# A change to a kernel

A Trainium2 kernel in raw Bass. Each change is traced through the code before it is run; then its result is given, and at the end why.

## The inputs

The reference program's inputs, by name, type and shape:

~~~text
L0_attn_x: float32 [4, 512, 128]
L0_attn_Wq: float32 [128, 1024]
L0_attn_Wk: float32 [128, 1024]
L0_attn_Wv: float32 [128, 1024]
L0_attn_Wo: float32 [1024, 128]
L0_attn_bo: float32 [128]
L0_ffn_gate_w: float32 [128, 8]
L0_ffn_gate_b: float32 [8]
L0_ffn_W1: float32 [8, 128, 512]
L0_ffn_b1: float32 [8, 512]
L0_ffn_W2: float32 [8, 512, 128]
L0_ffn_b2: float32 [8, 128]
L0_c: float32 [4, 128]
L0_wmod: float32 [128, 768]
L1_attn_Wq: float32 [128, 128]
L1_attn_bq: float32 [128]
L1_attn_Wkd: float32 [128, 64]
L1_attn_bkd: float32 [64]
L1_attn_Wku: float32 [32, 256]
L1_attn_bku: float32 [256]
L1_attn_Wo: float32 [128, 128]
L1_attn_bo: float32 [128]
L1_ffn_gate_w: float32 [8, 128]
L1_ffn_w1: float32 [8, 448, 128]
L1_ffn_w2: float32 [8, 128, 448]
L1_ffn_w3: float32 [8, 448, 128]
L1_c: float32 [4, 128]
L1_wmod: float32 [128, 768]
L2_attn_norm_w: float32 [128]
L2_attn_W_in: float32 [128, 192]
L2_attn_b_in: float32 [192]
L2_attn_W_x: float32 [64, 64]
L2_attn_b_x: float32 [64]
L2_attn_W_dt: float32 [64, 64]
L2_attn_b_dt: float32 [64]
L2_attn_W_out: float32 [64, 128]
L2_attn_b_out: float32 [128]
L2_ffn_gate_w: float32 [15, 128]
L2_ffn_fc1_w: float32 [15, 256, 128]
L2_ffn_fc1_b: float32 [15, 256]
L2_ffn_geglu_mult: float32 [15, 128]
L2_ffn_fc2_w: float32 [15, 128, 128]
L2_ffn_fc2_b: float32 [15, 128]
L2_ffn_s_fc1_w: float32 [512, 128]
L2_ffn_s_fc1_b: float32 [512]
L2_ffn_s_geglu_mult: float32 [256]
L2_ffn_s_fc2_w: float32 [128, 256]
L2_ffn_s_fc2_b: float32 [128]
L2_c: float32 [4, 128]
L2_wmod: float32 [128, 768]
L3_attn_Wq: float32 [128, 1024]
L3_attn_Wk: float32 [128, 1024]
L3_attn_Wv: float32 [128, 1024]
L3_attn_Wo: float32 [1024, 128]
L3_attn_bo: float32 [128]
L3_ffn_rms_w: float32 [128]
L3_ffn_gate_w: float32 [64, 128]
L3_ffn_w13: float32 [64, 128, 128]
L3_ffn_w2: float32 [64, 64, 128]
L3_ffn_sw_gate: float32 [128, 64]
L3_ffn_sw_up: float32 [128, 64]
L3_ffn_sw_down: float32 [64, 128]
L3_c: float32 [4, 128]
L3_wmod: float32 [128, 768]
~~~

## The kernel

This version passes the check below. Parts that the changes do not touch are left out, as marked.

~~~python
from contextlib import ExitStack, contextmanager
import concourse.bass as bass
from concourse import mybir
import numpy as np
ALU = mybir.AluOpType
ACT = mybir.ActivationFunctionType
F32 = mybir.dt.float32
F32R = mybir.dt.float32r
BF16 = mybir.dt.bfloat16
I32 = mybir.dt.int32
U32 = mybir.dt.uint32
AX_X = mybir.AxisListType.X
P = 128
B = 4
S = 512
Q = S // P
NT = B * Q
T = B * S
# ... lines 19 to 27 left out
        self.sem = sem
        self.base = 0
# ... lines 30 to 36 left out
def signal(core, name):
    if name not in core.signals:
        core.signals[name] = Signal(core.ctx.enter_context(core.nc.semaphore(name)))
    return core.signals[name]
def stage_ends(core, **totals):
    for name, total in totals.items():
        core.signals[name].base += total
def three_passes(pe, out, w_hi, w_lo, a_hi, a_lo, start=True):
    pe.matmul(out, w_hi, a_hi, start=start, stop=False, skip_group_check=True)
    pe.matmul(out, w_hi, a_lo, start=False, stop=False, skip_group_check=True)
    return pe.matmul(out, w_lo, a_hi, start=False, stop=True, skip_group_check=True)
def setup(core, x, ct, wmod):
    nc = core.nc
    sb = lambda name, shape, dt=F32: core.ctx.enter_context(nc.sbuf_tensor(name, shape, dt))
    core.x = sb("x_tok", [P, NT, P])
    core.h = sb("h_feat", [P, T])
    core.ident = sb("ident", [P, P])
    core.ident_bf = sb("ident_bf", [P, P], BF16)
    core.mask = sb("causal_mask", [P, P], BF16)
    core.gate_f = sb("gate_feat", [P, 2, LAYERS, B])
    core.own_tile = sb("own_tile", [P, S])
    core.ones = sb("ones", [P, P])
    core.ones_r = sb("ones_r", [P, P], F32R)
    core.shift = sb("shift", [P, LAYERS, 2, B])
    core.scale = sb("scale", [P, LAYERS, 2, B])
    core.gate = sb("gate", [P, LAYERS, 2, B, P])
    core.g_rows = nc.dram_tensor("g_rows", [17, T], F32).ap()
    core.zeros = sb("zeros", [P, 1024])
    core.slots_in = nc.dram_tensor("slots_in", [L3_SLOTS, P], F32).ap()
    core.slots_out = nc.dram_tensor("slots_out", [L3_SLOTS, P], F32).ap()
# ... lines 67 to 69 left out
    (loaded, consts, silu_c, mod_psum, mod_free, gate_step, gate_psum, by_act, by_dve) = (signal(core, n) for n in (
        "loaded", "consts", "silu_c", "mod_psum", "mod_free", "gate_step", "gate_psum", "gate_by_act", "gate_by_dve"))
    rows = [(l, k) for l in range(LAYERS) for k in range(2)]
    with ExitStack() as ctx:
        tmp = lambda name, shape, dt=F32: ctx.enter_context(nc.sbuf_tensor(name, shape, dt))
# ... lines 75 to 81 left out
        with nc.Block() as block:
            @block.sync
            def _(sp):
# ... lines 85 to 88 left out
                for k in range(ZERO_FILLS):
                    part = L3_SLOTS // ZERO_FILLS
                    sp.dma_start(core.slots_in[k * part:(k + 1) * part, :].rearrange("(p r) d -> p (r d)", p=P),
                                 core.zeros[:]).then_inc(zeroed.sem, 16)
                sp.wait_ge(*x_loaded(16))
            @block.gpsimd
            def _(pool):
                pool.memset(core.zeros[:], 0.0).then_inc(consts.sem, 1)
# ... lines 97 to 102 left out
                pool.affine_select(out=core.own_tile[:], in_=core.own_tile[:], compare_op=ALU.not_equal, fill=1.0,
                                   base=0, pattern=[[-1, Q], [0, P]], channel_multiplier=1).then_inc(consts.sem, 1)
                for m in (core.ident, core.ident_bf):
                    pool.affine_select(out=m[:], in_=m[:], compare_op=ALU.not_equal, fill=1.0, base=0,
                                       pattern=[[-1, P]], channel_multiplier=1).then_inc(consts.sem, 1)
                pool.affine_select(out=core.mask[:], in_=core.mask[:], compare_op=ALU.is_ge, fill=NEG, base=0,
                                   pattern=[[-1, P]], channel_multiplier=1).then_inc(consts.sem, 1)
            @block.scalar
            def _(act):
                act.wait_ge(*loaded(32))
                act.activation(sc[:], c_sb[:], ACT.Silu).then_inc(silu_c.sem, 1)
                for n, (l, k) in enumerate(rows):
                    if n % 2:
                        act.wait_ge(*gate_psum(n + 1))
                        act.copy(core.gate[:, l, k], gate_ps[:, n % 4]).then_inc(by_act.sem, 1)
# ... lines 118 to 136 left out
            def _(dve):
# ... lines 138 to 148 left out
                for half in range(2):
                    dve.tensor_copy(core.shift[:, :, half, :], mod_ps[:, 2 + 2 * half]).then_inc(mod_free.sem, 1)
# ... lines 151 to 156 left out
    stage_ends(core, loaded=32, x_loaded=16, consts=CONSTS, silu_c=1, mod_psum=1, mod_free=4, gate_step=4,
               gate_psum=2 * LAYERS, gate_by_act=LAYERS, gate_by_dve=LAYERS)
def layer_norm(core, layer, half):
# ... lines 160 to 163 left out
    with ExitStack() as ctx:
        tmp = lambda name, shape, dt=F32: ctx.enter_context(nc.sbuf_tensor(f"{name}_{layer}{half}", shape, dt))
# ... lines 166 to 176 left out
        with nc.Block() as block:
# ... lines 178 to 210 left out
            def _(act):
# ... lines 212 to 220 left out
                def modulate(b):
                    act.wait_ge(*tr(b + 1))
                    act.activation(core.h[:, b * S:(b + 1) * S], ps[:, b % 2, :], ACT.Identity,
                                   bias=core.shift[:, layer, half, b:b + 1],
                                   scale=core.scale[:, layer, half, b:b + 1]).then_inc(done.sem, 1)
# ... lines 226 to 243 left out
    stage_ends(core, ln_stats=B, ln_aggr=B, ln_var=B, ln_std=B, ln_rstd=B, ln_shift=B, ln_normed_dve=B,
# ... lines 245 to 247 left out
def values(core, name, source, w, bias, width):
    nc = core.nc
    loaded, vps, va, vd, v_ones = (signal(core, n) for n in ("loaded", "v_psum", "v_by_act", "v_by_dve", "v_ones"))
    w_cleared = signal(core, "w_cleared")
# ... lines 252 to 257 left out
    with ExitStack() as ctx:
        w_sb = ctx.enter_context(nc.sbuf_tensor(f"wv_{name}", [P, width], F32))
# ... lines 260 to 305 left out
    stage_ends(core, loaded=16 if bias is None else 32, v_psum=len(jobs), v_by_act=len(jobs) // 2,
             v_by_dve=len(jobs) // 2, v_ones=2,
             w_cleared=0 if bias is None else 1)
def values_by_parts(core, name, w, width):
    nc = core.nc
    loaded, vps, va, vd, w_high, w_split, h_high, h_split = (signal(core, n) for n in (
# ... lines 312 to 314 left out
    with ExitStack() as ctx:
        tmp = lambda n, dt=F32: ctx.enter_context(nc.sbuf_tensor(f"{n}_{name}", [P, width], dt))
        w_sb, w_hi, w_lo = tmp("wv"), tmp("wv_high", F32R), tmp("wv_low", F32R)
# ... lines 318 to 321 left out
        with nc.Block() as block:
# ... lines 323 to 326 left out
            def _(pe):
                for n, (t, c) in enumerate(jobs):
                    if t == 0:
                        pe.wait_ge(*w_split(c + 1))
# ... lines 331 to 335 left out
                    three_passes(pe, ps[:, n % 4, :], core.h_hi[:, at], core.h_lo[:, at], w_hi[:, columns(c)],
                                 w_lo[:, columns(c)]).then_inc(vps.sem, 1)
            @block.scalar
            def _(act):
                def high(b):
                    act.copy(core.h_hi[:, tokens(b)], core.h[:, tokens(b)]).then_inc(h_high.sem, 1)
                high(0)
                act.wait_ge(*loaded(16))
                for c in range(width // C):
                    act.copy(w_hi[:, columns(c)], w_sb[:, columns(c)]).then_inc(w_high.sem, 1)
                for n, (t, c) in enumerate(jobs):
                    if t % Q == 0 and c == 0 and t // Q + 1 < B:
                        high(t // Q + 1)
                    if n % 2:
                        act.wait_ge(*vps(n + 1))
                        act.copy(v[:, t, columns(c)], bank(n)).then_inc(va.sem, 1)
            @block.vector
            def _(dve):
# ... lines 354 to 358 left out
                for c in range(width // C):
                    dve.wait_ge(*w_high(c + 1))
                    dve.tensor_tensor(w_lo[:, columns(c)], w_sb[:, columns(c)], w_hi[:, columns(c)].bitcast(F32),
                                      ALU.subtract).then_inc(w_split.sem, 1)
                for n, (t, c) in enumerate(jobs):
                    if t % Q == 0 and c == 0 and t // Q + 1 < B:
                        low(t // Q + 1)
                    if n % 2 == 0:
                        dve.wait_ge(*vps(n + 1))
                        dve.tensor_copy(v[:, t, columns(c)], bank(n)).then_inc(vd.sem, 1)
    stage_ends(core, loaded=16, v_psum=len(jobs), v_by_act=len(jobs) // 2, v_by_dve=len(jobs) // 2,
               w1_high=width // C, w1_split=width // C, h_high=B, h_split=B)
def wide_attention(core, layer, causal, wq, wk, wo, bo):
    nc = core.nc
    G, DV, SCALE = 8, 64, 64 ** -0.5
# ... lines 374 to 386 stand in the diff
        psum = lambda name, shape: ctx.enter_context(nc.psum_tensor(f"{name}_{layer}", shape, F32))
        wq_s, wk_s = tmp("wq_slot", [P, 2, P]), tmp("wk_slot", [P, 2, P])
        w_hi, w_lo = tmp("w_high", [P, 2, 2, P], F32R), tmp("w_low", [P, 2, 2, P], F32R)
        wo_sb, bo_sb, bog = tmp("wo_sb", [P, G, P]), tmp("bo_sb", [P, P]), tmp("bo_gated", [P, P])
        q_st, q_b = tmp("q_parts", [P, QR, S], F32R), tmp("q_parts_b", [P, QR, S], F32R)
        k_a, k_b = tmp("k_parts_a", [P, 4, S], F32R), tmp("k_parts_b", [P, 4, S], F32R)
        pt = tmp("probs_t", [P, 4, Q, S])
# ... lines 394 to 407 stand in the diff
        in_batch = lambda g: g % G
        keys = lambda i: (i + 1) * P if causal else S
        seen = lambda i: slice(i * P if causal else 0, S)
        half = lambda j: slice(j % 2 * 64, j % 2 * 64 + 64)
        other = lambda j: half(j + 1)
        max_rows = lambda j: slice(other(j).start, other(j).start + Q)
        turned = s_ps[0:Q, 1, 0:P]
        with nc.Block() as block:
            @block.sync
            def _(sp):
# ... lines 418 to 430 stand in the diff
                    s = g % 2
                    pool.wait_ge(*wslot[s](32 * (g // 2) + 32))
                    if g >= 2:
                        pool.wait_ge(*k_full(g - 1))
                    for m, w in enumerate((wq_s, wk_s)):
                        last = pool.tensor_tensor(w_hi[:, s, m, :], w[:, s, :], core.zeros[:, 0:P], ALU.add)
                    last.then_inc(w_high.sem, 1)
                    pool.wait_ge(*w_high(g + 1))
                    for m, w in enumerate((wq_s, wk_s)):
                        last = pool.tensor_tensor(w_lo[:, s, m, :], w[:, s, :], w_hi[:, s, m, :].bitcast(F32),
                                                  ALU.subtract)
                    last.then_inc(w_split.sem, 1)
                def select(j):
                    pool.wait_ge(*probs((j + 1) * Q))
                    pool.tensor_tensor(tick[:], core.zeros[:, 0:1], core.zeros[:, 0:1], ALU.add)
                    for i in range(Q):
                        own = pt[:, j % 4, i, i * P:(i + 1) * P]
                        last = pool.affine_select(out=own, in_=own, compare_op=ALU.is_ge, fill=0.0, base=0,
                                                  pattern=[[1, P]], channel_multiplier=-1)
                    last.then_inc(masked.sem, 1)
                    pool.wait_ge(*masked(j + 1))
                def sum_keys(j):
                    a, out = pt[:, j % 4], key_sums(j)
                    if j >= 4:
                        pool.wait_ge(*z_full(j // 2 - 1))
                    n = j * (Z_STEPS - 1)
                    if causal:
                        pool.tensor_copy(out[:, 0:P], a[:, 0, 0:P]).then_inc(z_step.sem, 1)
                        n += 1
                    else:
                        pool.wait_ge(*probs(j * Q + 2))
                    pool.tensor_tensor(out[:, seen(1)], a[:, 0, seen(1)], a[:, 1, seen(1)], ALU.add).then_inc(z_step.sem, 1)
                    for c in range(2, Q):
                        n += 1
                        pool.wait_ge(*z_step(n))
                        if not causal:
                            pool.wait_ge(*probs(j * Q + c + 1))
                        last = pool.tensor_tensor(out[:, seen(c)], out[:, seen(c)], a[:, c, seen(c)], ALU.add)\
# ... lines 469 to 487 stand in the diff
                    if b:
                        pool.wait_ge(*x_biased(b))
                    pool.tensor_tensor(bog[:], bo_sb[:], core.gate[:, layer, 0, b, :], ALU.mult).then_inc(bo_gated.sem, 1)
                    pool.wait_ge(*bo_gated(b + 1))
                    xb = core.x[:, Q * b:Q * b + Q, :]
                    pool.tensor_tensor(xb, xb, bog[:].unsqueeze(1).broadcast_to([P, Q, P]), ALU.add)\
                        .then_inc(x_biased.sem, 1)
                for j in range(NJ + 1):
# ... lines 496 to 502 left out
            def _(pe):
                def project(g, m, made):
                    s, tokens = g % 2, slice(batch(g) * S, batch(g) * S + S)
                    if m == 0:
                        pe.wait_ge(*w_split(g + 1))
                    if made is not None:
                        pe.wait_ge(*made)
                    three_passes(pe, qk_ps[:], w_hi[:, s, m, :], w_lo[:, s, m, :], core.h_hi[:, tokens],
                                 core.h_lo[:, tokens]).then_inc((k_full if m else q_full).sem, 1)
                def scores(j, i):
# ... lines 513 to 515 left out
                    if i == 1 and j:
                        pe.wait_ge(*max_placed(j))
                    if j or i >= 2:
                        pe.wait_ge(*neg_max(j * Q + i - 1))
                    mm = pe.matmul(s_ps[:, i % 2, 0:keys(i)], q_st[:, j % QR, i * P:(i + 1) * P], k_a[:, j % 4, 0:keys(i)],
                                   start=True, stop=True)
                    if causal:
                        mm = pe.matmul(s_ps[:, i % 2, i * P:(i + 1) * P], core.ident_bf[:], core.mask[:], start=False,
                                       stop=True, skip_group_check=True)
# ... lines 525 to 531 stand in the diff
                    into = p_ps[:, i % 2, seen(i)]
                    pe.matmul(into, k_a[:, j % 4, i * P:(i + 1) * P], q_st[:, j % QR, seen(i)], start=True, stop=False)
                    if i == 0:
                        pe.wait_ge(*k_made(j + 1))
                        pe.wait_ge(*max_placed(j + 1))
                    pe.matmul(into, k_b[:, j % 4, i * P:(i + 1) * P], q_b[:, j % QR, seen(i)], start=False, stop=True)\
                      .then_inc(probs_full.sem, 1)
                def times_v(g, c):
                    if c == 0:
                        pe.wait_ge(*ctx_made(g))
                    pe.wait_ge(*(masked(2 * g + 2) if causal else probs((2 * g + 1) * Q + c + 1)))
                    for h in range(2):
                        j = 2 * g + h
                        f = (in_batch(g) * 2 + h) * DV
                        mm = pe.matmul(o_ps[half(h), seen(c)], core.v[:, batch(g) * Q + c, f:f + DV], pt[:, j % 4, c, seen(c)],
                                       start=c == 0, stop=c == Q - 1, skip_group_check=True)
                    if c == Q - 1:
# ... lines 549 to 565 stand in the diff
                        pe.wait_ge(*y_gated(batch(g)))
                    for q in range(Q):
                        mm = pe.matmul(y_ps[:, q * P:(q + 1) * P], ctx_t[:, q * P:(q + 1) * P], wo_sb[:, in_batch(g), :],
                                       start=in_batch(g) == 0 and q == 0, stop=in_batch(g) == G - 1,
                                       skip_group_check=True)
                    mm.then_inc(y_full.sem, 1)
                def window(j):
                    g = (j - 3) // 2
                    has_v = j >= 3 and g < NG
                    chunk = 0 if j % 2 else 2
                    has_t = 1 <= j <= NJ
                    if j < NJ:
# ... lines 578 to 591 stand in the diff
                        scores(j, 2)
                    if has_v:
# ... lines 594 to 601 stand in the diff
                        scores_t(j - 1, 3)
                    if j % 2:
                        if j >= 5:
                            project_out((j - 5) // 2)
                        if (j + 3) // 2 < NG:
                            project((j + 3) // 2, 0, k_made(j + 3))
                    elif j // 2 + 1 < NG:
                        project(j // 2 + 1, 1, q_made(j + 4))
# ... lines 610 to 613 left out
                for j in range(NJ + 4):
                    window(j)
            @block.scalar
            def _(act):
                def high_of_q(j):
                    if j % 2 == 0:
                        act.wait_ge(*q_full(j // 2 + 1))
                    act.mul(q_b[half(j), j % QR, :], qk_ps[half(j), :], SCALE)
                    act.mul(q_st[half(j), j % QR, :], qk_ps[half(j), :], SCALE).then_inc(q_high.sem, 1)
                def high_of_k(j, rows):
                    if j % 2 == 0:
                        act.wait_ge(*k_full(j // 2 + 1))
                    return act.copy(k_a[rows(j), j % 4, :], qk_ps[half(j), :])
                def exps(j, i):
                    act.wait_ge(*probs_full(j * Q + i + 1))
                    if i == 0 and j >= 4:
# ... lines 630 to 642 stand in the diff
                        for h in (2 * t, 2 * t + 1):
                            if j % 2 == 0:
                                high_of_q(h)
                            else:
# ... lines 647 to 665 stand in the diff
                def low_of_q(j):
                    dve.wait_ge(*q_high(j + 1))
                    dve.scalar_tensor_tensor(q_st[other(j), j % QR, :], qk_ps[half(j), :], SCALE,
                                             q_st[half(j), j % QR, :].bitcast(F32), ALU.mult, ALU.subtract)\
                       .then_inc(q_made.sem, 1)
                def low_of_k(j):
                    dve.wait_ge(*k_high(j + 1))
                    dve.tensor_tensor(k_b[half(j), j % 4, :], qk_ps[half(j), :], k_a[half(j), j % 4, :].bitcast(F32),
                                      ALU.subtract).then_inc(k_made.sem, 1)
                def maxima(j, i):
                    dve.wait_ge(*s_full(j * Q + i + 1))
                    dve.tensor_reduce(nm[:, j % 2, i:i + 1], s_ps[:, i % 2, 0:keys(i)], AX_X, ALU.max, negate=True)\
                       .then_inc(neg_max.sem, 1)
                def place_max(j):
                    dve.wait_ge(*max_turned(j + 1))
                    tiles = lambda a: a.rearrange("p (t c) -> p t c", t=Q)
                    dve.tensor_tensor(tiles(q_b[max_rows(j), j % QR, :]), turned.unsqueeze(1).broadcast_to([Q, Q, P]),
# ... lines 683 to 691 stand in the diff
                    dve.tensor_tensor(ctx_t[:], o_ps[:], rzb, ALU.mult).then_inc(ctx_made.sem, 1)
                def add_to_x(b):
                    dve.wait_ge(*y_full(G * (b + 1)))
                    dve.wait_ge(*ctx_made(min(G * (b + 1) + 1, NG)))
                    dve.tensor_tensor(yg, y_ps[:].rearrange("p (q d) -> p q d", q=Q),
                                      core.gate[:, layer, 0, b, :].unsqueeze(1).broadcast_to([P, Q, P]), ALU.mult)\
                       .then_inc(y_gated.sem, 1)
                    dve.wait_ge(*y_gated(b + 1))
                    dve.wait_ge(*x_biased(b + 1))
                    xb = core.x[:, Q * b:Q * b + Q, :]
                    dve.tensor_tensor(xb, xb, yg, ALU.add).then_inc(x_added.sem, 1)
                def window(j):
                    t, g = j // 2 + 1, (j - 4) // 2
# ... lines 705 to 710 stand in the diff
                        if j < NJ:
# ... lines 712 to 719 stand in the diff
                for h in range(2):
                    low_of_q(h)
                for h in range(2):
                    low_of_k(h)
                for j in range(NJ + 4):
                    window(j)
                add_to_x(B - 1)
# ... lines 727 to 733 stand in the diff
    nc = core.nc
    hpg = HEADS // groups
    Q_STEP = 4
    hv = hpg * dv
    split8 = minus is not None
    KK = wk.shape[1]
    NG = B * groups
    (loaded, out_scaled, x_biased, q_full, k_full, q_plain, k_plain, q_high, k_high, q_made, k_made, s_full,
     neg_max, diag_made, probs_full, probs, o_full, sums_inverse, ctx_ready, ctx_t_full, ctx_turned, y_full, x_added,
     q_cleared) = (signal(core, n) for n in (
         "loaded", "out_scaled", "x_biased", "q_full", "k_full", "q_plain", "k_plain", "q_high", "k_high", "q_made",
         "k_made", "s_full", "neg_max", "diag_made", "probs_full", "probs", "o_full", "sums_inverse", "ctx_ready",
         "ctx_t_full", "ctx_turned", "y_full", "x_added", "q_cleared"))
    wslot = [signal(core, "weights_slot0"), signal(core, "weights_slot1")]
    loads = 16 * (5 if split8 else 2)
    rows_cleared = signal(core, "rows_cleared")
    masked, b_cleared, max_turned, max_placed = (signal(core, n) for n in (
        "masked", "b_cleared", "max_turned", "max_placed"))
    w_high, w_split = signal(core, "w_high"), signal(core, "w_split")
    clears = (KK < P) + 2 * (hv < P)
    with ExitStack() as ctx:
        tmp = lambda name, shape, dt=F32: ctx.enter_context(nc.sbuf_tensor(f"{name}_{layer}", shape, dt))
        psum = lambda name, shape: ctx.enter_context(nc.psum_tensor(f"{name}_{layer}", shape, F32))
        wq_s = tmp("wq_slot", [P, 2, P])
        wk_s = tmp("wk_slot", [P, 2, P])
        if not split8:
            w_hi, w_lo = tmp("w_high", [P, 2, 2, P], F32R), tmp("w_low", [P, 2, 2, P], F32R)
# ... lines 761 to 768 left out
        bog = tmp("bo_gated", [P, B, P])
# ... lines 770 to 778 left out
        nm = tmp("neg_max", [P, 2, Q])
# ... lines 780 to 788 left out
        batch = lambda g: g // groups
        in_batch = lambda g: g % groups
# ... lines 791 to 793 left out
        half = lambda h: slice(h % 2 * 64, h % 2 * 64 + 64)
        other = lambda h: half(h + 1)
# ... lines 796 to 799 left out
        with nc.Block() as block:
            @block.sync
            def _(sp):
                sp.dma_start(wo_sb[:], wo.rearrange("g f n -> f g n")).then_inc(loaded.sem, 16)
                sp.dma_start(bo_sb[:], bo.broadcast_to([P, P])).then_inc(loaded.sem, 16)
# ... lines 805 to 808 left out
                def load(g, s):
                    sp.dma_start(wq_s[:, s, :], wq[in_batch(g), :, :]).then_inc(wslot[s].sem, 16)
                    sp.dma_start(wk_s[0:KK, s, :], wk[in_batch(g), :, :]).then_inc(wslot[s].sem, 16)
                if KK < P:
                    sp.wait_ge(*rows_cleared(1))
                load(0, 0)
                load(1, 1)
                with sp.Fori(1, NG // 2) as i:
                    for s in range(2):
                        sp.wait_ge(*(k_full if split8 else w_split)(2 * (i - 1) + s + 1))
                        load(2 * i + s, s)
            @block.gpsimd
            def _(pool):
                def split(g, s):
                    pool.wait_ge(*wslot[s](32 * (g // 2) + 32))
                    if not (isinstance(g, int) and g < 2):
                        pool.wait_ge(*k_full(g - 2 + 1))
                    for m, w in enumerate((wq_s, wk_s)):
                        last = pool.tensor_tensor(w_hi[:, s, m, :], w[:, s, :], core.zeros[:, 0:P], ALU.add)
                    last.then_inc(w_high.sem, 1)
                    pool.wait_ge(*w_high(g + 1))
                    for m, w in enumerate((wq_s, wk_s)):
                        last = pool.tensor_tensor(w_lo[:, s, m, :], w[:, s, :], w_hi[:, s, m, :].bitcast(F32),
                                                  ALU.subtract)
                    last.then_inc(w_split.sem, 1)
# ... lines 834 to 842 left out
                if KK < P:
                    pool.memset(wk_s[:], 0.0).then_inc(rows_cleared.sem, 1)
# ... lines 845 to 850 left out
                for b in range(B):
                    pool.tensor_tensor(wog[0:hv, b], wo_sb[:],
                                       core.gate[0:hv, layer, 0, b, :].unsqueeze(1).broadcast_to([hv, groups, P]),
# ... lines 854 to 858 left out
                for b in range(B):
                    xb = core.x[:, Q * b:Q * b + Q, :]
                    pool.tensor_tensor(xb, xb, bog[:, b, :].unsqueeze(1).broadcast_to([P, Q, P]), ALU.add)\
                        .then_inc(x_biased.sem, 1)
                if causal or not split8:
                    def select(g, h, i):
                        n = (g * hpg + h) * Q + i
                        pool.wait_ge(*probs(n + 1))
# ... lines 867 to 869 left out
                        pool.affine_select(out=own, in_=own, compare_op=ALU.is_ge, fill=0.0, base=0, pattern=[[1, P]],
                                           channel_multiplier=-1).then_inc(masked.sem, 1)
# ... lines 872 to 884 left out
            def _(pe):
# ... lines 886 to 891 left out
                def project_q(g, s, turned):
                    pe.wait_ge(*(wslot[s](32 * (g // 2) + 32) if split8 else w_split(g + 1)))
                    if turned is not None:
                        pe.wait_ge(*turned)
                    project(turn_ps[:], 0, wq_s, core.h, g, s).then_inc(q_full.sem, 1)
                def project_k(g, s, added):
                    if added is not None:
                        pe.wait_ge(*added)
                    project(add_ps[:], 1, wk_s, k_source, g, s).then_inc(k_full.sem, 1)
                def scores(g, s, h, i):
# ... lines 902 to 905 left out
                    if not (among_first(g, h, 1) and i < 2):
                        pe.wait_ge(*neg_max(n - 1))
# ... lines 908 to 914 left out
                def scores_t(g, s, h, i):
                    j = g * hpg + h
                    if not (among_first(g, h, 1) and i < 2):
                        pe.wait_ge(*probs(j * Q + i - 1))
# ... lines 919 to 923 left out
                    if i == 0:
                        pe.wait_ge(*(diag_made((j + 1) * Q) if split8 else max_placed(j + 1)))
# ... lines 926 to 932 left out
                    mm.then_inc(probs_full.sem, 1)
                def turn_max(g, h):
                    pe.wait_ge(*neg_max((g * hpg + h + 1) * Q))
                    pe.matmul(turned_max(h), nm[:, h % 2, :], core.ident[:].rearrange("p (a c) -> p a c", a=Q),
                              start=True, stop=True).then_inc(max_turned.sem, 1)
                def times_v(g, h, i):
                    j = g * hpg + h
                    pe.wait_ge(*(masked(j * Q + i + 1) if causal else probs((j + 1) * Q)))
# ... lines 941 to 948 left out
                    if i == Q - 1:
                        mm.then_inc(o_full.sem, 1)
# ... lines 951 to 957 left out
                def project_out(g, left):
# ... lines 959 to 963 left out
                    mm.then_inc(y_full.sem, 1)
# ... lines 965 to 1021 left out
            def _(act):
                def high_of_q(g, s, h):
                    if h == 0:
                        act.wait_ge(*q_full(g + 1))
                    if split8 and h == 0:
                        act.activation(q_f[:], turn_ps[:], ACT.Identity, scale=q_scale,
                                       bias=qb_s[:, bass.ds(in_batch(g), 1)]).then_inc(q_plain.sem, 1)
# ... lines 1029 to 1045 left out
                def exps(g, h, i):
                    n = (g * hpg + h) * Q + i
                    act.wait_ge(*probs_full(n + 1))
                    act.activation(pt[:, h % 2, i, seen_by(i)], p_ps[:, i % 2, seen_by(i)], ACT.Exp)\
                        .then_inc(probs.sem, 1)
# ... lines 1051 to 1187 left out
    stage_ends(core, loaded=loads, weights_slot0=16 * NG, weights_slot1=16 * NG, out_scaled=2 * B, x_biased=B,
               q_full=NG, k_full=NG, q_plain=NG if split8 else 0, k_plain=NG if split8 else 0,
# ... lines 1190 to 1195 left out
               max_turned=0 if split8 else heads,
               max_placed=0 if split8 else heads,
               w_high=0 if split8 else NG, w_split=0 if split8 else NG)
def route(core, layer, E, gate_w, gate_b, kind, source=None, chosen=None, weights=None):
    nc = core.nc
    K = 3 if kind == "renormed" else 2
    loaded, full, step, to_exp, exped, iotas = (signal(core, n) for n in
                                                ("loaded", "logits_full", "dve_step", "to_exp", "exped", "iotas"))
    g_cleared = signal(core, "g_cleared")
    counts = {}
    with ExitStack() as ctx:
        tmp = lambda name, shape, dt=F32: ctx.enter_context(nc.sbuf_tensor(f"{name}_r{layer}", shape, dt))
# ... lines 1208 to 1225 left out
        with nc.Block() as block:
# ... lines 1227 to 1252 left out
            def _(dve):
# ... lines 1254 to 1259 left out
                exps = 0
# ... lines 1261 to 1338 left out
    stage_ends(core, loaded=16 if gate_b is None else 32, logits_full=1, dve_step=counts["step"], to_exp=counts["exps"],
             exped=counts["exps"], g_cleared=2 if chosen is None else 0, iotas=2 if kind == "renormed" else 1)
class ExpertWeights:
    def __init__(self, core, ctx, layer, w1, w2, mult=None):
        tmp = lambda name, shape, dt=F32: ctx.enter_context(core.nc.sbuf_tensor(f"{name}_e{layer}", shape, dt))
        self.w1, self.w2, self.mult, self.zeros = w1, w2, mult, core.zeros
# ... lines 1345 to 1354 left out
    def load(self, sp, e, s):
        sp.dma_start(self.w1_s[:, s, :], self.w1[e, :, :]).then_inc(self.slot[s].sem, 16)
        sp.dma_start(self.w2_s[:, s, :], self.w2[e, :, :]).then_inc(self.slot[s].sem, 16)
        if self.mult is not None:
            sp.dma_start(self.mu_s[:, s, :], self.mult[e, :, :]).then_inc(self.slot[s].sem, 16)
# ... lines 1360 to 1372 left out
def gate_rows(core, layer, E, b2):
    nc = core.nc
    loaded, turned, g_copied, g_stored = (signal(core, n) for n in ("loaded", "g_turned", "g_copied", "g_stored"))
# ... lines 1376 to 1398 left out
    stage_ends(core, loaded=0 if b2 is None else 16, g_turned=B, g_copied=B, g_stored=16)
def experts(core, layer, E, FR, FB, func, weights, b1=None, biased=True):
# ... lines 1401 to 1407 left out
        signal(core, n) for n in (
         "h_high", "h_split", "up_full", "activated", "product_made", "weighed", "a_high", "a_made", "down_done",
         "y_copied", "y_turned"))
# ... lines 1411 to 1415 left out
    with ExitStack() as ctx:
        tmp = lambda name, shape, dt=F32: ctx.enter_context(nc.sbuf_tensor(f"{name}_e{layer}", shape, dt))
# ... lines 1418 to 1437 left out
        with nc.Block() as block:
            @block.sync
            def _(sp):
# ... lines 1441 to 1444 left out
                def load_token_weights(e, s, k):
                    if old(e, 2):
                        sp.wait_ge(*weighed((e - 2) * U + (k + 1) * U // 2))
                    half = slice(k * T // 2, (k + 1) * T // 2)
# ... lines 1449 to 1616 left out
    stage_ends(core, h_high=B, h_split=B, up_full=units, activated=units, product_made=units if glu else 0,
               weighed=units, a_high=units, a_made=units, down_done=units, w1_high=E, w1_split=E,
               w2_scaled=E if weights.mult is not None else 0, w2_high=E, w2_split=E, y_copied=B, y_turned=B,
               weights_slot0=16 * loads * ((E + 1) // 2), weights_slot1=16 * loads * (E // 2),
# ... lines 1621 to 1625 left out
    loaded, full, gelu, lat = (signal(core, n) for n in ("loaded", "lat_psum", "lat_gelu", "lat_made"))
# ... lines 1627 to 1663 left out
    stage_ends(core, loaded=32, lat_psum=B, lat_gelu=B, lat_made=B, lat_rest_set=2)
def rms_norm(core, name, layer, half, eps, w, out_tok, out_feat):
    nc = core.nc
    names = ("loaded", "squared", "sq_summed", "rms_step", "rms_root", "h_turned", "h_scaled", "n_turned", "n_made")
    (loaded, squared, summed, step, root, h_turned, h_scaled, n_turned, n_made) = (signal(core, n) for n in names)
    with ExitStack() as ctx:
        tmp = lambda nm, shape, dt=F32: ctx.enter_context(nc.sbuf_tensor(f"{nm}_{name}", shape, dt))
# ... lines 1671 to 1676 left out
        s_ps = ctx.enter_context(nc.psum_tensor(f"rms_s_{name}", [P, NT], F32))
# ... lines 1678 to 1738 left out
    stage_ends(core, loaded=16, squared=B, sq_summed=1, rms_step=2 + B, rms_root=1, h_turned=B, h_scaled=B, n_turned=B,
             n_made=B)
# ... lines 1741 to 1745 left out
    (loaded, p_full, uz_made, sg_made, ud_full, ut_made, dt_made, step, y_made, out_full, out_added, cleared) = (
        signal(core, n) for n in names)
    with ExitStack() as ctx:
        tmp = lambda nm, shape, dt=F32: ctx.enter_context(nc.sbuf_tensor(f"gs_{nm}", shape, dt))
# ... lines 1750 to 1840 left out
    stage_ends(core, loaded=128, gs_cleared=4, p_full=B, uz_made=B, sg_made=B, ud_full=B, ut_made=B, dt_made=B, scan_step=3 * B,
             y_made=B, out_full=B, out_added=B)
def dispatch(core, hot, ws, idx_f, slot, tokens):
# ... lines 1844 to 1847 left out
    E = L3_E
    counts = {}
    with ExitStack() as ctx:
        tmp = lambda name, shape, dt=F32: ctx.enter_context(nc.sbuf_tensor(f"d_{name}", shape, dt))
# ... lines 1852 to 1854 left out
        before = tmp("before", [P, NT, E], BF16)
# ... lines 1856 to 1860 left out
        with nc.Block() as block:
            @block.gpsimd
            def _(pool):
                pool.memset(ones[:], 1.0).then_inc(tri_set.sem, 1)
                pool.wait_ge(*tri_set(1))
                pool.affine_select(out=tri[:], in_=ones[:], compare_op=ALU.is_gt, fill=0.0, base=0, pattern=[[1, P]],
                                   channel_multiplier=-1).then_inc(tri_set.sem, 1)
# ... lines 1868 to 1914 left out
    stage_ends(core, dve_step=counts["step"], tri_set=2, m_set=1, r_set=NT, pos_full=1, slot_set=1, scattered=32 * NT,
             slots_zeroed=16 * ZERO_FILLS)
def slot_experts(core, rms_w, w13, w2, y_next):
    nc = core.nc
    G = 4
# ... lines 1920 to 1923 left out
    (loaded, xb_turned, xt_made, gu_full, silu_made, hh_made, yb_full, yb_copied) = (signal(core, n) for n in names)
# ... lines 1925 to 1932 left out
        tmp = lambda name, shape, dt=F32: ctx.enter_context(nc.sbuf_tensor(f"se_{name}", shape, dt))
# ... lines 1934 to 2048 left out
    stage_ends(core, loaded=16, hh_cleared=1, y_cleared=1,
             xb_turned=NW, xt_made=NW, gu_full=NW, silu_made=NW, hh_made=NW, yb_full=NW, yb_copied=NW,
             ring_slot0=12 * NW, ring_slot1=12 * NW, ring_slot2=12 * NW, ring_slot3=12 * NW,
             stored_even=8 * NW, stored_odd=8 * NW)
def combine(core, xn, ws, slot, y, w_gate, w_up, w_down):
# ... lines 2054 to 2056 left out
    (loaded, gu_full, silu_made, hh_made, shared_full, step) = (signal(core, n) for n in names)
    gathered = [signal(core, f"gathered{b}") for b in range(B)]
    with ExitStack() as ctx:
        tmp = lambda name, shape, dt=F32: ctx.enter_context(nc.sbuf_tensor(f"cm_{name}", shape, dt))
# ... lines 2061 to 2065 left out
        sh = ctx.enter_context(nc.psum_tensor("cm_sh", [P, B, S], F32))
        with nc.Block() as block:
# ... lines 2068 to 2103 left out
            def _(dve):
# ... lines 2105 to 2111 left out
                for b in range(B):
                    dve.wait_ge(*shared_full(b + 1))
                    dve.wait_ge(*gathered[b](16 * 2 * Q))
                    for k in range(2):
                        for q in range(Q):
                            t = b * Q + q
                            base = sh[:, b, q * P:(q + 1) * P] if k == 0 else acc[:, t, :]
# ... lines 2119 to 2302 left out
~~~

## The check

Each version is built for the chip and then run in the instruction-level simulator with its race detector on. The run must end, and the outputs must be finite and agree with the reference within bounds. A version can fail by a data race, a semaphore race, a deadlock, NaN or inf, wrong values, a read of memory that it has not written, or a refusal by the build. The simulator fills memory that was never written with NaN and refuses most reads of bytes that still belong to an earlier tile.

## Change 1, to the kernel above

~~~diff
--- before.py
+++ after.py
@@ -374,13 +374,13 @@
     NG, NJ = B * G, B * HEADS
     QR = 5
     (loaded, x_biased, bo_gated, q_full, k_full, q_high, k_high, q_made, k_made, s_full, neg_max, max_turned, max_placed,
-     probs_full, probs, masked, z_step, z_summed, z_full, z_inverse, z_spread, z_copied, o_full, ctx_made, y_full, y_gated, x_added,
+     probs_full, probs, masked, z_step, z_summed, z_full, z_inverse, z_spread, o_full, ctx_made, y_full, y_gated, x_added,
      w_high, w_split, cleared) = (signal(core, n) for n in (
          "loaded", "x_biased", "bo_gated", "q_full", "k_full", "q_high", "k_high", "q_made", "k_made", "s_full", "neg_max",
-         "max_turned", "max_placed", "probs_full", "probs", "masked", "z_step", "z_summed", "z_full", "z_inverse", "z_spread", "z_copied", "o_full",
+         "max_turned", "max_placed", "probs_full", "probs", "masked", "z_step", "z_summed", "z_full", "z_inverse", "z_spread", "o_full",
          "ctx_made", "y_full", "y_gated", "x_added", "w_high", "w_split", "b_cleared"))
     wslot = [signal(core, "weights_slot0"), signal(core, "weights_slot1")]
-    CLEARS = 9
+    CLEARS = 8
     Z_STEPS = Q if causal else Q - 1
     with ExitStack() as ctx:
         tmp = lambda name, shape, dt=F32: ctx.enter_context(nc.sbuf_tensor(f"{name}_{layer}", shape, dt))
@@ -394,14 +394,14 @@
         zs = tmp("key_sums", [P, 2, S])
         rz = tmp("z_inverse", [P, P])
         to_rows = tmp("z_to_rows", [P, 2, 32])
-        nm = tmp("neg_max", [P, 2, Q])
+        nm = tmp("neg_max", [P, 2, Q], F32R)
+        ident_r = tmp("ident_r", [P, P], F32R)
         tick = tmp("tick", [P, 1])
         ctx_t = tmp("ctx_t", [P, S])
-        yg = core.h[:, 2 * S:3 * S].rearrange("p (q d) -> p q d", q=Q)
+        yg = core.h[:, 3 * S:4 * S].rearrange("p (q d) -> p q d", q=Q)
         rzb = core.h[:, 2 * S:3 * S]
-        more_sums = core.h[:, 0:S], core.h[:, 3 * S:4 * S]
+        more_sums = core.h[:, 0:S], core.h[:, S:2 * S]
         key_sums = lambda j: zs[:, j % 2, :] if j % 4 < 2 else more_sums[j % 2]
-        spread = core.h[:, S:2 * S].rearrange("p (q d) -> p q d", q=Q)
         s_ps, p_ps = psum("s_ps", [P, 2, S]), psum("p_ps", [P, 2, S])
         qk_ps, o_ps, z_ps, y_ps = (psum(n, [P, S]) for n in ("qk_ps", "o_ps", "z_ps", "ya_ps"))
         batch = lambda g: g // G
@@ -418,13 +418,24 @@
                 def load(g):
                     sp.dma_start(wq_s[:, g % 2, :], wq[in_batch(g), :, :]).then_inc(wslot[g % 2].sem, 16)
                     sp.dma_start(wk_s[:, g % 2, :], wk[in_batch(g), :, :]).then_inc(wslot[g % 2].sem, 16)
+                def spread_totals(g):
+                    sp.wait_ge(*z_inverse(g + 1))
+                    if g:
+                        sp.wait_ge(*ctx_made(g))
+                    for c in range(Q):
+                        for h in range(2):
+                            row = 32 * c + 16 * h
+                            sp.dma_start(rzb[half(h), c * P:(c + 1) * P], rz[row:row + 1, :].broadcast_to([DV, P]))\
+                              .then_inc(z_spread.sem, 16)
                 load(0)
                 load(1)
                 sp.dma_start(wo_sb[:], wo.rearrange("g f n -> f g n")).then_inc(loaded.sem, 16)
                 sp.dma_start(bo_sb[:], bo.broadcast_to([P, P])).then_inc(loaded.sem, 16)
-                for g in range(2, NG):
-                    sp.wait_ge(*w_split(g - 1))
-                    load(g)
+                for g in range(NG):
+                    if g + 2 < NG:
+                        sp.wait_ge(*w_split(g + 1))
+                        load(g + 2)
+                    spread_totals(g)
             @block.gpsimd
             def _(pool):
                 def split(g):
@@ -469,19 +480,15 @@
                                    .then_inc((z_step if c < Q - 1 else z_summed).sem, 1)
                 split(0)
                 split(1)
-                pool.memset(spread, 0.0).then_inc(cleared.sem, 1)
+                pool.tensor_tensor(ident_r[:], core.ident[:], core.zeros[:, 0:P], ALU.add).then_inc(cleared.sem, 1)
                 pool.memset(to_rows[:], 0.0).then_inc(cleared.sem, 1)
                 pool.wait_ge(*cleared(2))
-                pool.affine_select(out=spread.rearrange("p q (h d) -> p q h d", h=2),
-                                   in_=spread.rearrange("p q (h d) -> p q h d", h=2), compare_op=ALU.not_equal, fill=1.0,
-                                   base=0, pattern=[[-32, Q], [-16, 2], [0, DV]], channel_multiplier=1)\
-                    .then_inc(cleared.sem, 1)
                 for h in range(2):
                     pool.memset(to_rows[:, h, h * 16:h * 16 + 16], 1.0).then_inc(cleared.sem, 1)
                 for m in (q_b, k_b):
                     pool.memset(m[:].bitcast(F32), 0.0).then_inc(cleared.sem, 1)
                 for h in range(2):
-                    pool.wait_ge(*cleared(7 + h))
+                    pool.wait_ge(*cleared(6 + h))
                     pool.memset(k_b[max_rows(h), h::2, :].bitcast(F32), 1.0).then_inc(cleared.sem, 1)
                 pool.wait_ge(*loaded(32))
                 for b in range(B):
@@ -525,7 +532,7 @@
                     mm.then_inc(s_full.sem, 1)
                 def turn_max(j):
                     pe.wait_ge(*neg_max((j + 1) * Q))
-                    pe.matmul(turned, nm[:, j % 2, :], core.ident[:], start=True, stop=True).then_inc(max_turned.sem, 1)
+                    pe.matmul(turned, nm[:, j % 2, :], ident_r[:], start=True, stop=True).then_inc(max_turned.sem, 1)
                 def scores_t(j, i):
                     if j or i >= 2:
                         pe.wait_ge(*probs(j * Q + i - 1))
@@ -549,17 +556,12 @@
                         mm.then_inc(o_full.sem, 1)
                 def totals(g):
                     pe.wait_ge(*z_summed(2 * g + 2))
-                    pe.wait_ge(*ctx_made(g))
+                    pe.wait_ge(*z_inverse(g))
                     for h in range(2):
                         for c in range(Q):
                             mm = pe.matmul(z_ps[32 * c:32 * c + 32, 0:P], to_rows[:, h, :], key_sums(2 * g + h)[:, c * P:(c + 1) * P],
                                            start=h == 0, stop=h == 1, tile_position=(0, 32 * c), skip_group_check=True)
                     mm.then_inc(z_full.sem, 1)
-                def spread_totals(g):
-                    pe.wait_ge(*z_inverse(g + 1))
-                    for c in range(Q):
-                        mm = pe.matmul(z_ps[:, c * P:(c + 1) * P], spread[:, c, :], rz[:], start=True, stop=True)
-                    mm.then_inc(z_spread.sem, 1)
                 def project_out(g):
                     pe.wait_ge(*ctx_made(g + 1))
                     if in_batch(g) == 0:
@@ -578,14 +580,14 @@
                         scores(j, 0)
                     if has_t:
                         turn_max(j - 1)
+                    if has_v and chunk:
+                        totals(g)
                     if has_v:
                         times_v(g, chunk)
                     if has_t:
                         scores_t(j - 1, 0)
                     if j < NJ:
                         scores(j, 1)
-                    if has_v and chunk:
-                        totals(g)
                     if has_t:
                         scores_t(j - 1, 1)
                     if j < NJ:
@@ -594,8 +596,6 @@
                         times_v(g, chunk + 1)
                     if has_t:
                         scores_t(j - 1, 2)
-                    if has_v and chunk:
-                        spread_totals(g)
                     if j < NJ:
                         scores(j, 3)
                     if has_t:
@@ -630,13 +630,6 @@
                         act.wait_ge(*o_full((j - 4) // 2 + 1))
                         act.wait_ge(*z_summed(j - 3))
                     act.activation(pt[:, j % 4, i, seen(i)], p_ps[:, i % 2, seen(i)], ACT.Exp).then_inc(probs.sem, 1)
-                def copy_totals(g):
-                    act.wait_ge(*z_spread(g + 1))
-                    if g:
-                        act.wait_ge(*ctx_made(g))
-                    if in_batch(g) == 1 and batch(g):
-                        act.wait_ge(*x_added(batch(g)))
-                    act.copy(rzb, z_ps[:]).then_inc(z_copied.sem, 1)
                 def window(j):
                     t = j // 2 + 1
                     if t < NG and j < NJ:
@@ -647,19 +640,15 @@
                                 high_of_k(h, half)
                                 high_of_k(h, other).then_inc(k_high.sem, 1)
                     if 1 <= j <= NJ:
-                        for i in range(3):
+                        for i in range(Q):
                             exps(j - 1, i)
-                    if j % 2 == 0 and 4 <= j < 2 * NG + 4:
-                        copy_totals((j - 4) // 2)
-                    if 1 <= j <= NJ:
-                        exps(j - 1, 3)
                 act.wait_ge(*cleared(CLEARS))
                 for h in range(2):
                     high_of_q(h)
                 for h in range(2):
                     high_of_k(h, half)
                     high_of_k(h, other).then_inc(k_high.sem, 1)
-                for j in range(NJ + 4):
+                for j in range(NJ + 1):
                     window(j)
             @block.vector
             def _(dve):
@@ -683,9 +672,11 @@
                                       tiles(core.own_tile[0:Q, :]), ALU.mult).then_inc(max_placed.sem, 1)
                 def invert(g):
                     dve.wait_ge(*z_full(g + 1))
+                    if g:
+                        dve.wait_ge(*z_spread(128 * g))
                     dve.reciprocal(rz[:], z_ps[:, 0:P]).then_inc(z_inverse.sem, 1)
                 def normalise(g):
-                    dve.wait_ge(*z_copied(g + 1))
+                    dve.wait_ge(*z_spread(128 * (g + 1)))
                     dve.wait_ge(*o_full(g + 1))
                     if g:
                         dve.wait_ge(*y_full(g))
@@ -705,6 +696,8 @@
                     ends = j % 2 == 0 and 0 <= g < NG
                     if 1 <= j <= NJ:
                         place_max(j - 1)
+                    if ends:
+                        invert(g)
                     for i in range(Q):
                         if i == 3 and ends:
                             normalise(g)
@@ -712,8 +705,6 @@
                             maxima(j, i)
                         if j < NJ and t < NG and i in (1, 2):
                             (low_of_k if j % 2 else low_of_q)(2 * t + i - 1)
-                        if i == 0 and ends:
-                            invert(g)
                     if j % 2 == 0 and j >= 6 and ((j - 6) // 2) % G == G - 1:
                         add_to_x(((j - 6) // 2) // G)
                 dve.wait_ge(*cleared(CLEARS))
@@ -727,7 +718,7 @@
     stage_ends(core, loaded=32, weights_slot0=16 * NG, weights_slot1=16 * NG, x_biased=B, bo_gated=B, q_full=NG, k_full=NG,
                q_high=NJ, k_high=NJ, q_made=NJ, k_made=NJ, s_full=NJ * Q, neg_max=NJ * Q, max_turned=NJ, max_placed=NJ,
                probs_full=NJ * Q, probs=NJ * Q, masked=NJ if causal else 0, z_step=NJ * (Z_STEPS - 1), z_summed=NJ, z_full=NG,
-               z_inverse=NG, z_spread=NG, z_copied=NG, o_full=NG, ctx_made=NG, y_full=NG, y_gated=B, x_added=B, w_high=NG, w_split=NG,
+               z_inverse=NG, z_spread=128 * NG, o_full=NG, ctx_made=NG, y_full=NG, y_gated=B, x_added=B, w_high=NG, w_split=NG,
                b_cleared=CLEARS)
 def attention(core, layer, groups, dv, causal, k_source, wq, wk, wo, bo, q_bias=None, k_bias=None, minus=None,
               q_scale=1.0, k_scale=1.0):
~~~

### Trace

1. The hunks in order.
- Header: `z_copied` goes and `CLEARS` becomes 8.
- Buffers: `nm` becomes F32R and `ident_r` (F32R) is added. `yg` moves to h columns 3S:4S and `rzb` stays at 2S:3S. `more_sums` becomes 0:S and S:2S. `spread` goes.
- SP: `spread_totals(g)` issues 8 DMAs from `rz` to `rzb`, each adding 16 to `z_spread`. The load loop is merged with it.
- Pool: `ident_r` is written in place of the memset of `spread`, and the `affine_select` is removed. The waits become `cleared(6 + h)`.
- PE: `turn_max` uses `ident_r`. `totals` waits `z_inverse(g)` instead of `ctx_made(g)` and moves ahead of `times_v(g, chunk)`. The PE `spread_totals` goes.
- ACT: `copy_totals` goes with its waits on `z_spread`, `ctx_made` and `x_added`. Four exps run in a row over NJ + 1 windows.
- DVE: `invert` gains a wait on `z_spread(128 * g)` and moves after `place_max`. `normalise` waits `z_spread(128 * (g + 1))`.
- Totals: `z_spread=128 * NG`.

2. Does the clear count agree? `ident_r` gives 1 and the `to_rows` memset 2. The two half memsets bring it to 4, those of `q_b` and `k_b` to 6, and the two ones-memsets to 8. `cleared(6)` before the first ones-memset covers `q_b` and `k_b`, and `cleared(7)` covers the next. This matches `CLEARS = 8`.

3. Who writes `ident_r` before its first read? Pool writes it in full, and DVE starts its windows after `cleared(CLEARS)`. PE's `turn_max(0)` waits `neg_max(Q)`, which comes from DVE maxima that follow that wait. `nm` is written by `tensor_reduce` as F32R, and both matmul operands are then F32R. A rounded maximum shifts every score of one row by the same amount, so the shift cancels in the softmax.

4. Is `z_ps` safe after `totals` moved? `totals(g)` waits `z_inverse(g)`, so the reciprocal of group g-1 has read the bank. `invert(g)` waits `z_full(g + 1)` before reading it. No other remaining instruction shown uses `z_ps`. The dropped `ctx_made(g)` had also protected the spread result in that bank, and that result no longer exists.

5. Are `rz` and `rzb` safe with DMAs? The DMAs of group g wait `z_inverse(g + 1)`, so `rz` is written. For g > 0 they also wait `ctx_made(g)`, so the old `rzb` has been read. `invert(g)` waits `z_spread(128 * g)` before overwriting `rz`. Eight DMAs of 16 make 128, and `normalise(0)` waits for 128. Group 1's DMAs cannot be issued before `z_inverse(2)`, and `invert(1)` itself follows the wait for 128. DMAs of two groups therefore never mix under one threshold. That respects the Trainium skill's page "DMA: Bandwidth & Descriptors", where only the full count shows that the data has landed. The row copies cover rows 32c + 16h, c = 0..3 and h = 0..1, into all 128 partitions by 512 columns. That source is a repeated SBUF row; the same page allows a DMA source to repeat.

6. Does `yg` still need the removed `x_added` wait? It stood there because `rzb` shared the bytes of `yg`, and now they differ. `yg` is written and read by DVE only. Between two batches DVE waits many times on PE results that depend on later DVE results. `more_sums` uses 0:S and S:2S, disjoint from both. `sum_keys(4)` waits `z_full(1)` before it reuses slot 0.

7. Does the merged SP loop still deliver weights in time? The old loop issued `load(g)` after `w_split(g - 1)` and nothing else. The new order is: `load(0)`, `load(1)`, wo, bo; then g = 0: wait `w_split(1)`, `load(2)`, `spread_totals(0)`; then g = 1: wait `w_split(2)`, `load(3)`, `spread_totals(1)`. `load(3)` now stands behind `sp.wait_ge(*z_inverse(g + 1))` with g = 0, that is `z_inverse(1)`.

8. Who raises `z_inverse` to 1? `invert(0)` on DVE, under `ends = j % 2 == 0 and 0 <= g < NG` with `g = (j - 4) // 2`. Window 2 gives g = -1, so the first is window 4. It waits `z_full(1)`, which `totals(0)` on PE raises. PE calls that under `has_v and chunk`, with g = (j - 3) // 2. Window 3 is odd and has chunk 0, so the first call is in PE window 4.

9. What does PE need to reach window 4? The end of window 3 is odd: `if (j + 3) // 2 < NG: project((j + 3) // 2, 0, k_made(j + 3))`. With j = 3 and NG = 32 this is `project(3, 0, k_made(6))`, and with m = 0 it begins with `pe.wait_ge(*w_split(4))`.

10. What raises `w_split` to 4? Pool's `split(3)`, after `pool.wait_ge(*wslot[s](32 * (g // 2) + 32))` with s = 1, which is 32 + 32 = 64. `load(1)` gives 32 and `load(3)` the other 32. The pool loop's call order is left out, but any `split(3)` has this wait.

11. Could an earlier window escape it? Window 1 calls `project(2, 0, ...)`, which needs `w_split(3)` and `load(2)`. SP issues that before its first `z_inverse` wait, so PE passes. Window 2 calls `project(2, 1, q_made(6))`, which uses the same split weights. In window 3 the cycle closes: PE `project(3, 0)` waits for Pool `split(3)`, which waits for SP `load(3)`. SP waits for `z_inverse(1)` from DVE `invert(0)`, which waits for PE `totals(0)` in window 4, behind `project(3, 0)`. The same-queue wait blocks SP, so `load(3)` cannot overtake it. No timing changes this.

12. Is the new place of `totals` itself a cycle? `z_summed(2g + 2)` at window 2g + 4 needs exps of head 2g + 1, made in ACT window 2g + 2. DVE's earlier `invert` follows `place_max(j - 1)`, whose `turn_max(j - 1)` stands before `totals` on PE. No separate cycle follows from either move.

13. Weighing. The cycle of steps 7 to 11 is certain on every schedule, at the fourth weight group, before any output is finished. Lesser doubts are the F32R result of the max reduction and the repeated SBUF row at build. The forecast is a deadlock among SP, DVE, PE and Pool.

Verdict before the run: it deadlocks (chance of passing: 3 in 100).

### Result

The version was refused by the build.

~~~text
ValueError: Cannot broadcast partition dimension for SBTensorHandle or PSumTensorHandle
  line 2221, in build: wide_attention(core, 0, False, d["l0_wq"], d["l0_wk"], d["l0_wo"], d["l0_bo"])
  line 416, in wide_attention: @block.sync
  line 438, in _: spread_totals(g)
  line 428, in spread_totals: sp.dma_start(rzb[half(h), c * P:(c + 1) * P], rz[row:row + 1, :].broadcast_to([DV, P]))\
~~~

## Trying a fix

The build stops on the source `rz[row:row + 1, :].broadcast_to([DV, P])`, added by the change in `spread_totals`. `rz` is an SBUF tensor, and the message refuses to broadcast its partition dimension; here one row would become `DV` = 64. Step 5 took a repeatable source for enough. `bo.broadcast_to([P, P])` is a DMA source too, but `bo` is no SBUF tensor. A repair must spread rows from DRAM: store `rz`, await the full count, then read each row broadcast. By the page "DMA: Bandwidth & Descriptors", indexing the destination partitions in a later dimension would mis-address SBUF. The deadlock of steps 7 to 11 lies behind the refusal. PE reaches `totals(g)` in window 2g + 4, after `project(g + 3, 0)`, so `load(g + 3)` must precede `spread_totals(g)`; issuing `load(g + 4)` first leaves margin.

~~~diff
--- before.py
+++ after.py
@@ -381,4 +381,6 @@
          "ctx_made", "y_full", "y_gated", "x_added", "w_high", "w_split", "b_cleared"))
     wslot = [signal(core, "weights_slot0"), signal(core, "weights_slot1")]
+    z_stored = signal(core, "z_stored")
+    z_rows = nc.dram_tensor(f"z_rows_{layer}", [P, P], F32).ap()
     CLEARS = 8
     Z_STEPS = Q if causal else Q - 1
@@ -421,4 +423,6 @@
                 def spread_totals(g):
                     sp.wait_ge(*z_inverse(g + 1))
+                    sp.dma_start(z_rows[:, :], rz[:]).then_inc(z_stored.sem, 16)
+                    sp.wait_ge(*z_stored(16 * (g + 1)))
                     if g:
                         sp.wait_ge(*ctx_made(g))
@@ -426,5 +430,5 @@
                         for h in range(2):
                             row = 32 * c + 16 * h
-                            sp.dma_start(rzb[half(h), c * P:(c + 1) * P], rz[row:row + 1, :].broadcast_to([DV, P]))\
+                            sp.dma_start(rzb[half(h), c * P:(c + 1) * P], z_rows[row:row + 1, :].broadcast_to([DV, P]))\
                               .then_inc(z_spread.sem, 16)
                 load(0)
@@ -432,9 +436,10 @@
                 sp.dma_start(wo_sb[:], wo.rearrange("g f n -> f g n")).then_inc(loaded.sem, 16)
                 sp.dma_start(bo_sb[:], bo.broadcast_to([P, P])).then_inc(loaded.sem, 16)
-                for g in range(NG):
-                    if g + 2 < NG:
-                        sp.wait_ge(*w_split(g + 1))
-                        load(g + 2)
-                    spread_totals(g)
+                for g in range(2, NG + 4):
+                    if g < NG:
+                        sp.wait_ge(*w_split(g - 1))
+                        load(g)
+                    if g >= 4:
+                        spread_totals(g - 4)
             @block.gpsimd
             def _(pool):
@@ -719,5 +724,5 @@
                q_high=NJ, k_high=NJ, q_made=NJ, k_made=NJ, s_full=NJ * Q, neg_max=NJ * Q, max_turned=NJ, max_placed=NJ,
                probs_full=NJ * Q, probs=NJ * Q, masked=NJ if causal else 0, z_step=NJ * (Z_STEPS - 1), z_summed=NJ, z_full=NG,
-               z_inverse=NG, z_spread=128 * NG, o_full=NG, ctx_made=NG, y_full=NG, y_gated=B, x_added=B, w_high=NG, w_split=NG,
+               z_inverse=NG, z_spread=128 * NG, z_stored=16 * NG, o_full=NG, ctx_made=NG, y_full=NG, y_gated=B, x_added=B, w_high=NG, w_split=NG,
                b_cleared=CLEARS)
 def attention(core, layer, groups, dv, causal, k_source, wq, wk, wo, bo, q_bias=None, k_bias=None, minus=None,
~~~

The broadcast now starts from DRAM, and `z_stored` reaches 16 * (g + 1) before its rows are read. The next store follows `invert(g + 1)`, which waited for all eight loads, so neither `rz` nor `z_rows` is overwritten early. `load(g + 4)` waits for `w_split(g + 3)`, which PE needs in window 2g + 1, and for g > 0 it also stands behind `spread_totals(g - 1)`, whose `totals(g - 1)` PE reaches in window 2g + 2, before `project(g + 4, 0)`, so the cycle opens. Remaining risks are the F32R reduction, the large count of `z_spread`, and the left-out Pool order. Passing is somewhat more likely than not. Chance of passing: 66 in 100.

The patched version passed the check.

The run confirms that the build accepts the rows broadcast from `z_rows`, and that the patched version ends with values within bounds; it was not run on a chip. The patch cures the fault for the check. The passage before the run says that a repair must spread the rows from DRAM. That is too strict: the kernel before the change spread them on chip, with the matmul of `spread` against `rz`. The patch gives up the direct copy from `rz` to `rzb`: SP now waits for `z_stored` before the eight loads. The reordered weight loads were never tested apart from the new source, so no run isolates the deadlock.

## Why change 1 failed

The rule comes from the build: the partition dimension of an SBUF or PSUM handle keeps its size, in a DMA source as well. The schedule plays no part in it. Before the change PE spread the totals with a matmul of `spread` against `rz`, and ACT copied the result into `rzb`, so nothing broadcast an on-chip partition. The printed `turned.unsqueeze(1).broadcast_to([Q, Q, P])` leaves dimension 0 at its own size.

On a chip. The build refuses this version, so no program exists and nothing reaches a chip.

The trace in hindsight. Step 5 went wrong: it took a rule about repeated elements in a DMA source and never tested it against the builder's call on an SBUF operand. A comparison with `bo.broadcast_to([P, P])` and with the `unsqueeze(1)` form of the SBUF broadcasts would have shown that the new line alone, among these, widens an on-chip partition dimension. Step 13 named the repeated SBUF row as a doubt at build but ranked it below the deadlock, although a build refusal comes before any wait is executed.

The deadlock of steps 7 to 11 holds up on a recount, but the failing version never ran far enough to show it. The patched version does not have that cycle: its SP loop issues `load(g + 4)` before `spread_totals(g)`, so `load(3)` and `load(4)` both come before the first wait on `z_inverse`.

To carry over. When a change adds a `broadcast_to` on an SBUF or PSUM operand, check that dimension 0 keeps its size, even for a DMA source, and rank a possible build refusal ahead of any deadlock at run time.
